# A change to a kernel

A Trainium2 kernel in Tile. Each change is traced through the code before it is run; then its result is given, and at the end why.

## The inputs

From the reference program:

~~~python
kernel_name = 'mk_prb_d2_jaxref_r4_de5c35'
~~~

The reference program's inputs, by name, type and shape:

~~~text
L0_attn_x: float32 [8, 512, 256]
L0_attn_Wq: float32 [256, 1024]
L0_attn_Wk: float32 [256, 1024]
L0_attn_Wv: float32 [256, 1024]
L0_attn_Wproj: float32 [1024, 256]
L0_attn_q_rms_w: float32 [64]
L0_attn_k_rms_w: float32 [64]
L0_attn_omega: float32 [16]
L0_attn_u: float32 [16, 64]
L0_ffn_gate_w: float32 [32, 256]
L0_ffn_gate_b: float32 [32]
L0_ffn_w1: float32 [32, 257, 1024]
L0_ffn_w2: float32 [32, 1025, 256]
L1_attn_W_K: float32 [256, 256]
L1_attn_W_V: float32 [256, 256]
L1_attn_W1: float32 [64, 256]
L1_attn_W2: float32 [256, 64]
L1_attn_m1: float32 [64, 256]
L1_attn_m2: float32 [256, 64]
L1_ffn_router_w: float32 [16, 256]
L1_ffn_router_b: float32 [16]
L1_ffn_w1: float32 [1024, 256]
L1_ffn_b1: float32 [1024]
L1_ffn_w2: float32 [256, 1024]
L1_ffn_b2: float32 [256]
~~~

## The kernel

This version passes the check below. Parts that the changes do not touch are left out, as marked.

~~~python
from contextlib import ExitStack
import concourse.bass as bass
import concourse.tile as tile
from concourse import mybir
from concourse._compat import with_exitstack
from concourse.masks import make_identity
F32 = mybir.dt.float32
BF16 = mybir.dt.bfloat16
AF = mybir.ActivationFunctionType
ALU = mybir.AluOpType
AX = mybir.AxisListType
PSUM = bass.MemoryType.PSUM
# ... lines 13 to 15 left out
NC = C // P
# ... lines 17 to 23 left out
NSP = 3
NSER = 7
E, FH, BPG = 32, 1024, 4
# ... lines 27 to 31 left out
NFC = OUTF // P
# ... lines 33 to 37 left out
    pass
class Op:
    __slots__ = ("eng", "cost", "fn", "deps", "prio", "acq", "rel", "mode", "end", "left", "users",
                 "got", "readers", "last")
class Plan:
    LAT = {"PE": 220, "DVE": 140, "ACT": 140, "POOL": 90, "DMA": 0}
    SWITCH = 96
    SECOND = 57, 104
    def __init__(self, **slots):
        self.ops = []
        self.slots = {k: [(0.0, i) for i in range(n)] for k, n in slots.items()}
        self.tiles = {}
        self.pairs = [[0.0, 0.0] for _ in range(4)]
    def op(self, eng, cost, fn, deps, prio, acq=(), rel=(), mode="F", lat=0):
        o = Op()
        o.eng, o.cost, o.fn, o.prio, o.acq, o.rel, o.mode = eng, cost, fn, prio, acq, rel, mode
        o.deps = list(deps)
        o.end = lat
        self.ops.append(o)
        return o
    def tile(self, r, k=0):
        return self.tiles[r][self.now.got[r][k]]
    def when(self, r):
        if r == "w":
            return sorted((max(p), k) for k, p in enumerate(self.pairs) if None not in p)
        if r == "b":
            return sorted((t, 2 * k + h) for k, p in enumerate(self.pairs)
                          for h, t in enumerate(p) if t is not None)
        return self.slots[r]
    def take(self, r, at):
        if r == "w":
            k = self.when(r)[0][1]
            self.pairs[k] = [None, None]
            return k
        if r == "b":
            def other(k):
                return self.pairs[k // 2][1 - k % 2]
            k = min(self.when(r), key=lambda x: (x[0] > at, other(x[1]) is not None, -(other(x[1]) or 0), x[0]))[1]
            self.pairs[k // 2][k % 2] = None
            return k
        return self.slots[r].pop(0)[1]
    def give(self, r, k, at):
        if r == "w":
            self.pairs[k] = [at, at]
        elif r == "b":
            self.pairs[k // 2][k % 2] = at
        else:
            self.slots[r].append((at, k))
            self.slots[r].sort()
    def emit(self):
        for o in self.ops:
            o.users = []
        for o in self.ops:
            o.left = len(o.deps)
            for d in o.deps:
                d.users.append(o)
        order = sorted(self.ops, key=lambda o: o.prio)
        free = dict.fromkeys(self.LAT, 0.0)
        mode = "F"
        ready = {e: [o for o in order if o.eng == e and not o.left] for e in free}
# ... lines 98 to 103 stand in the diff
            horizon = order[low].prio + self.AHEAD
            best = None
            for e, ops in ready.items():
                pick = None
# ... lines 108 to 114 stand in the diff
                    need = {}
                    for r in o.acq:
                        need[r] = need.get(r, 0) + 1
                    ok = True
                    for r, n in need.items():
                        s = self.when(r)
                        if len(s) < n:
                            ok = False
                            break
                        start = max(start, s[n - 1][0])
                    if ok and e != "PE" and (pick is None or start < pick[0] - 1e-6):
                        pick = (start, o)
                        if start <= free[e]:
                            break
                    if ok and e == "PE":
                        able.append((start, o))
                if able:
                    pick = self.choose(able, free[e], mode)
                if pick and (best is None or pick[0] < best[0]):
                    best = pick
            start, o = best
            cost = o.cost
            if o.eng == "PE":
                if o.mode != mode:
                    cost += self.SWITCH
                    if o.mode == "F":
                        cost += self.SECOND[cost > 700]
                mode = o.mode
            free[o.eng] = start + cost
            o.end += start + cost + self.LAT[o.eng]
            o.got, o.readers, o.last = {}, 0, 0
            for r in o.acq:
                o.got.setdefault(r, []).append(self.take(r, start))
            for r in o.rel:
                k, end = 0, o.end
                if not isinstance(r, str):
                    by, r, k, *n = r
                    by.readers = (by.readers or (n or [1])[0]) - 1
                    by.last = end = max(by.last, end)
                    if by.readers:
                        continue
                    k = by.got[r][k]
                self.give(r, k, end)
            self.now = o
            ready[o.eng].remove(o)
            done.add(id(o))
            left -= 1
            o.fn()
            for x in o.users:
                x.left -= 1
# ... lines 165 to 175 stand in the diff
        can = [o for s, o in able if s <= now + 1e-6]
        alone = mode == "F" and sum(o.mode == "R" for o in can) < 2
        def due(o):
            if o.mode == mode:
                return o.prio - self.SAME
            if "F" not in (o.mode, mode):
                return o.prio - self.OTHER
            return o.prio + self.ALONE * (alone and o.mode == "R")
        best = min(can, key=due)
        return now, best
@with_exitstack
def tile_two_layer_block(
    ctx: ExitStack,
    tc: tile.TileContext,
    x: bass.AP,
    wq: bass.AP,
    wk: bass.AP,
    wv: bass.AP,
    wproj: bass.AP,
    q_rms_w: bass.AP,
    k_rms_w: bass.AP,
    omega: bass.AP,
    u: bass.AP,
    gate_w: bass.AP,
    gate_b: bass.AP,
    ew1: bass.AP,
    ew2: bass.AP,
    a_wk: bass.AP,
    a_w1: bass.AP,
    a_w2: bass.AP,
    router_w: bass.AP,
    router_b: bass.AP,
    f_w1: bass.AP,
    f_b1: bass.AP,
    f_w2: bass.AP,
    f_b2: bass.AP,
    out: bass.AP,
):
    nc = tc.nc
    ctx.enter_context(nc.allow_non_contiguous_dma(reason="small vectors"))
    const = ctx.enter_context(tc.tile_pool(name="const", bufs=1))
    res = ctx.enter_context(tc.tile_pool(name="res", bufs=B))
    ewp = ctx.enter_context(tc.tile_pool(name="ew", bufs=5))
    psum = ctx.enter_context(tc.tile_pool(name="psum", bufs=1, space=PSUM))
    banks = {
        "w": [[psum.tile([P, 512], F32, tag=f"w{k}{h}", name=f"w{k}{h}") for h in range(2)]
              for k in range(4)],
    }
    ident = const.tile([P, P], F32, tag="ident", name="ident")
    make_identity(nc, ident)
    ident16 = const.tile([P, P], BF16, tag="ident16", name="ident16")
    make_identity(nc, ident16)
    later = const.tile([P, T], BF16, tag="later", name="later")
    bst = const.tile([P, NPR, T], BF16, tag="bst", name="bst")
    nhalf = const.tile([P, 8], F32, tag="nhalf", name="nhalf")
    nc.gpsimd.memset(nhalf, -0.5)
    cj = const.tile([P, NT], F32, tag="cj", name="cj")
    nc.gpsimd.iota(cj, pattern=[[-P, NT]], base=MID, channel_multiplier=-1,
                   allow_small_or_imprecise_dtypes=True)
    def rsqrt(pool, src, n, tag):
# ... lines 236 to 249 left out
    with tc.tile_pool(name="pb", bufs=2) as pb, tc.tile_pool(name="pb1", bufs=1) as pb1:
        NU = NPR * NT
# ... lines 252 to 259 left out
        plan.tiles = banks
# ... lines 261 to 265 left out
        def turn_halves(dst, src, one=None, back=False):
# ... lines 267 to 278 left out
        after = mybir.DependencyInfo(mybir.DependencyClass.Sync, mybir.DependencyReason.DATA)
        def cross(dst, lhs, rhs, n, cost, deps, w, acq, rel=()):
            m = Grp()
            def go(part):
                if part == 0:
                    m.outs = dst()
                    m.last = []
                for k in range(n):
                    for i in range(2):
# ... lines 288 to 292 left out
                        if part == 0 and k == n - 1:
                            m.last.append(x.ins.name)
                        if part == 1 and k == 0:
                            tc.add_manual_dep(x.ins, m.seen, after, reason="row halves change")
            a = op("PE", cost, lambda: go(0), deps, w, acq=["w", *acq], mode="R")
            def see():
                x = nc.vector.memset(seen, 0.0)
                m.seen = x.ins.name
                for other in m.last:
                    tc.add_manual_dep(x.ins, other, after, reason="row halves change")
            f = op("DVE", 72, see, [a], w)
            return a, op("PE", cost, lambda: go(1), [f], w, rel=rel, mode="R")
# ... lines 305 to 316 left out
        def row_scales():
# ... lines 318 to 320 left out
            for h in range(2):
                k = slice(h * D, (h + 1) * D)
                for j in range(2):
                    first = NSP * j
                    nc.gpsimd.affine_select(
                        out=rows[k, j, :], in_=rows[k, j, :], compare_op=ALU.is_ge, fill=0.0,
                        base=-first, pattern=[[-2 * NSP, NPR]], channel_multiplier=1,
                    )
                    nc.gpsimd.affine_select(
                        out=rows[k, j, :], in_=rows[k, j, :], compare_op=ALU.is_ge, fill=0.0,
                        base=first + NSP - 1, pattern=[[2 * NSP, NPR]], channel_multiplier=-1,
# ... lines 332 to 346 left out
        op("PE", 4260, warm, (), -30.0, acq=["b"], rel=["b"])
# ... lines 348 to 352 left out
        def load(dst, src, prio, cost=470, acq=(), by="DMA"):
            go = nc.scalar if by == "ACT" else nc.sync
            return op(by, 100 if by == "ACT" else cost, lambda: go.dma_start(dst, src), (), prio,
# ... lines 356 to 373 left out
        v_w = [op("DVE", 70, lambda: nc.vector.tensor_scalar(
            w128[:, 0:1], w128[:, 0:1], D**-0.5, None, ALU.mult), v_w, -9.0)]
# ... lines 376 to 382 left out
        def log1p_steps(z, y, y2, p):
            v = nc.vector
            out = [
                lambda: v.tensor_scalar(y(), z(), 2.0, None, ALU.add),
# ... lines 387 to 391 left out
            for k in range(NSER - 1, -1, -1):
                out.append(lambda k=k: v.scalar_tensor_tensor(
                    p(), p(), 2.0 / (2 * k + 1), (y2 if k else y)(), ALU.add, ALU.mult))
            return out
        oz, oy, oy2 = (om[:, k, :] for k in (1, 2, 3))
        deps = [op("DVE", 86, lambda: nc.vector.scalar_tensor_tensor(
            oz, om[:, 0, :], -1.0, om[:, 0, :], ALU.mult, ALU.min), [v_om], -6.9)]
# ... lines 399 to 401 left out
        deps = [op("DVE", 86, lambda: nc.vector.scalar_tensor_tensor(
            om_sb, om[:, 0, :], 0.0, om_sb, ALU.max, ALU.add), deps, -6.5)]
        v_om = [op("DVE", 86, lambda: nc.vector.tensor_mul(om_sb, om_sb, slope), deps + [v_sl], -6.4,
                   rel=["pr0"])]
# ... lines 406 to 422 left out
        def gate_weights(g, at, behind):
# ... lines 424 to 437 left out
            s = [op("DVE", 334, lambda: nc.vector.tensor_reduce(
                m.un, m.sq[:, :HG], AX.X, ALU.add), [*d, *behind], at + 0.01)]
            d = [op("DVE", 334, lambda: nc.vector.tensor_mul(
                mine, mine, kwb.unsqueeze(1).to_broadcast([P, HG, D])), d, at + 0.015)]
            r = [op("POOL", 1030, lambda: nc.gpsimd.tensor_tensor(m.un, m.un, phalf, ALU.pow),
                    s, at + 0.02)]
            r = [op("DVE", 86, lambda: nc.vector.tensor_scalar(m.un, m.un, U_EPS, None, ALU.max),
                    r, at + 0.03)]
            r = [op("DVE", 86, lambda: nc.vector.reciprocal(m.un, m.un), r, at + 0.04)]
            d = [op("DVE", 598, products, d + s + w_qk[g][:1], at + 0.07)]
            d = [op("DVE", 598, lambda: nc.vector.tensor_reduce(
                m.gw.rearrange("p k h -> p (k h)"), m.sq, AX.X, ALU.add), d, at + 0.08)]
            w_g[g] = [op("DVE", 86, lambda: nc.vector.tensor_mul(
                wvg_sb[:, :, g, GW:], m.gw, m.un.unsqueeze(1).to_broadcast([P, NC, HG])),
                d + r, at + 0.09, rel=["sq"] + (["eh", "gT"] if g == NHG - 1 else []))]
        x_in = {}
        x_T = {}
        def norm_rows(b, at, parts):
# ... lines 456 to 470 left out
            for k, ts in enumerate(parts):
                a_ = at + 0.3 * k
                t0, t1 = ts[0], ts[-1] + 1
                first = -26.0 + k if k < 2 else -23.35
                ld = op("DMA", 470 * len(ts), lambda ts=ts: fetch(ts), (),
                        a_ - 8 if b else first, lat=2000,
# ... lines 477 to 483 left out
                ve = op("DVE", 86, lambda t0=t0, t1=t1: nc.vector.tensor_scalar(
                    m.ve[:, t0:t1], m.mv[:, t0:t1, 1], EPS, None, ALU.add), ag, a_ + 0.02)
# ... lines 486 to 490 left out
                    nb = op("DVE", 86, lambda t0=t0, t1=t1: nc.vector.scalar_tensor_tensor(
                        m.ve[:, t0:t1], m.mv[:, t0:t1, 0], -1.0, m.rs[:, t0:t1],
                        ALU.mult, ALU.mult), [rs], a_ + 0.04)
                for t in ts:
# ... lines 495 to 499 left out
                        xn = op("DVE", 334, lambda t=t: nc.vector.tensor_scalar(
                            m.x[:, t, :], m.x[:, t, :], m.mv[:, t, 0:1], m.rs[:, t : t + 1],
                            ALU.subtract, ALU.mult), [rs], a_ + 0.1)
                    pt = {}
                    def turn(t=t, pt=pt):
                        pt[0] = w_tile()
                        turn_halves(pt[0], m.x[:, t, :])
# ... lines 507 to 512 left out
                    tn = op("PE", 218, turn, [xn], a_ + 0.2, acq=["w"], mode="R")
# ... lines 514 to 531 left out
        tg = op("PE", 150, turn_gw, [v_g, begun], 4.0, acq=["b"], mode="G")
        v_g = op("DVE", 130, lambda: nc.vector.tensor_copy(
            gwT, early.pg[:, : NC * E].rearrange("p (c e) -> p c e", c=NC)), [tg], 4.1, rel=[(tg, "b", 0), "xr"])
# ... lines 535 to 545 left out
        tb = op("PE", 600, turn_eb, [ld], 20.0, acq=["b"], rel=["eh"], mode="G")
        v_eb = op("DVE", 334, lambda: nc.vector.tensor_copy(
            eb1T, early.pe[:, : FH // P * E].rearrange("p (k e) -> p k e", e=E)), [tb], 20.1,
            rel=[(tb, "b", 0)])
        merged = []
        def choose(half, at):
            m = Grp()
            bs = range(half * BPG, (half + 1) * BPG)
            def wide(name):
                return pb.tile([P, T], F32, tag="yT", name=f"{name}_{half}", bufs=NPR * NHG + 3)
            def logits():
                m.lg = b_tile()
                for dc in range(NC):
                    for i, b in enumerate(bs):
# ... lines 560 to 575 left out
            def turn():
                m.pt = b_tile()
                for t in range(NT):
                    nc.tensor.transpose(
                        m.pt[:, t * P : (t + 1) * P], psel[:, half, t * P : (t + 1) * P], ident
                    )
# ... lines 582 to 584 left out
            def merge():
                m.pm = b_tile()
                for t in range(NT):
                    for i, b in enumerate(bs):
# ... lines 589 to 607 left out
            xt = [o for b in bs for two in x_T[b] for o in two]
            d = [op("PE", 1716, logits, xt + [v_g], at, acq=["b"], mode="E")]
            d = [op("ACT", 575, biased, d + v_b, at + 0.1, acq=["yT"], rel=[(d[0], "b", 0)])]
            d = [op("DVE", 598, lambda: nc.vector.tensor_reduce(
                m.nm, m.logit, AX.X, ALU.max, negate=True), d, at + 0.2)]
# ... lines 613 to 618 left out
            d = [op("DVE", 598, lambda: nc.vector.tensor_sub(psel[:, half, :], m.prob, m.rest), d,
                    at + 0.8, rel=["yT"] * 3)]
            d = [op("PE", 436, turn, d, at + 1.0, acq=["b"])]
            d = [op("DVE", 598, out, d, at + 1.1, acq=["yT"], rel=[(d[0], "b", 0)])]
            d = [op("PE", 1720, merge, d, at + 1.3, acq=["b"], rel=["yT"] + ["ew"] * BPG, mode="E")]
            d = [op("DVE", 334, m_out, d, at + 1.4, acq=["xr"], rel=[(d[0], "b", 0)])]
            d = [op("PE", 218, m_turn, d, at + 1.5, acq=["b"], rel=["xr"])]
# ... lines 626 to 640 left out
        def produce(n):
# ... lines 642 to 645 left out
            def project_one(t, w):
# ... lines 647 to 661 left out
                a = op("PE", 1716, q_k, [*x_T[b][t], *w_qk[g]], at + w, acq=["b", "tm"])
                projected.append(a)
                v = op("PE", 876, val, [*x_T[b][t], *w_v[g], *w_g[g]], at + w + 0.01,
# ... lines 665 to 667 left out
            def project_two(t0, w):
# ... lines 669 to 676 left out
                def q_k():
                    two = bank(s.pq)
                    return two
                def val():
                    two = bank(s.pv)
                    return [x[:, : GW + HG] for x in two]
                a0, a = cross(q_k, x_of, lambda k, rows: wqk_sb[rows, k, g, :], NC, 1716,
                              [*x_T[b][t0], *x_T[b][t0 + 1]] + w_qk[g] + vals[-1:], at + w, ["tm"] * 2)
                projected.append(a)
                v0, v = cross(val, x_of, lambda k, rows: wvg_sb[rows, k, g, :], NC, 876,
                              [*x_T[b][t0], *x_T[b][t0 + 1]] + w_v[g] + w_g[g], at + w + 0.01, ["v"] * 2)
                vals.append(v)
                for t in ts:
                    project(t, w + T_W[t - t0], a0, a, v0, v, t > t0)
            def project(t, w, a0, a, v0, v, last, psum="w"):
                cols = slice(t * P, (t + 1) * P)
                def qk_out():
                    s.tm[t] = pb.tile([P, 2 * HG, D], F32, tag="tm", name=f"tm_{n}_{t}")
                    nc.scalar.copy(s.tm[t], s.pq[t].rearrange("p (h d) -> p h d", d=D))
                def square():
                    s.sq[t] = pb.tile([P, 2 * HG, D], F32, tag="sq", name=f"sq_{n}_{t}", bufs=1)
                    nc.scalar.activation(s.sq[t], s.tm[t], AF.Square)
                def v_out():
                    s.v[t] = pb.tile([P, GW], F32, tag="v", name=f"v_{n}_{t}", bufs=2 * NT + 1)
                    nc.scalar.copy(s.v[t], s.pv[t][:, :GW])
                def g_out():
                    if t == 0:
                        s.gl = pb.tile([P, NT * HG], F32, tag="gl", name=f"gl_{n}")
                    nc.vector.tensor_copy(
                        s.gl[:, t * HG : (t + 1) * HG], s.pv[t][:, GW : GW + HG]
                    )
                def total():
                    s.ss[t] = pb.tile([P, 2 * HG], F32, tag="ss", name=f"ss_{n}_{t}")
                    nc.vector.tensor_reduce(s.ss[t], s.sq[t], AX.X, ALU.add)
                def mean():
                    nc.vector.tensor_scalar(s.ss[t], s.ss[t], 1.0 / D, EPS, ALU.mult, ALU.add)
                def root():
                    s.rs[t] = rsqrt(pb, s.ss[t], 2 * HG, "rsqk")
                def scale():
                    nc.vector.tensor_mul(
                        s.tm[t], s.tm[t],
                        s.rs[t].unsqueeze(2).to_broadcast([P, 2 * HG, D]),
                    )
                def g_scale():
                    gl = s.gl[:, t * HG : (t + 1) * HG]
                    nc.vector.tensor_mul(gl, gl, s.rs[t][:, HG:])
                def turn():
                    if t == 0:
                        s.qT = pb.tile([P, NPR, T], F32, tag="qT", name=f"qT_{n}")
                        s.kT = pb.tile([P, NPR, T], F32, tag="kT", name=f"kT_{n}")
                    flat = s.tm[t].rearrange("p h d -> p (h d)")
                    s.pt[t] = w_tile()
                    turn_halves(s.pt[t], flat)
                def q_out(h):
                    nc.scalar.activation(
                        s.qT[:, :, t * P + h * D : t * P + (h + 1) * D],
                        blocks(s.pt[t][h], 2 * NPR)[:, :NPR, :], AF.Copy, scale=w128[:, 0:1],
                    )
                def k_out(h):
                    nc.vector.tensor_scalar(
                        s.kT[:, :, t * P + h * D : t * P + (h + 1) * D],
                        blocks(s.pt[t][h], 2 * NPR)[:, NPR:, :], w128[:, 1:2], None, ALU.mult,
                    )
                cp = op("ACT", 485, qk_out, [a], at + w + 0.05, rel=[(a0, psum, 0)] if last else [])
                sq = op("ACT", 575, square, [cp], at + w + 0.1, acq=["sq"])
                if n == 0 and t == NT - 1:
                    for c in consts[2:]:
                        c.deps.append(sq)
                vo = op("ACT", 272, v_out, [v], at + w + 0.1)
                first = ["gl"] if t == 0 else []
                go = op("DVE", 73, g_out, [v, vo], at + w + 0.1, acq=first, rel=[(v0, psum, 0)] if last else [])
                ss = op("DVE", 598, total, [sq], at + w + 0.2, acq=["ss"], rel=["sq"])
                mn = op("DVE", 77, mean, [ss], at + w + 0.21)
                rt = op("POOL", 1650, root, [mn], at + w + 0.22, acq=["rs"], rel=["ss"])
                tm = op("DVE", 598, scale, [rt], at + w + 0.3)
                gs = op("DVE", 73, g_scale, [rt, go], at + w + 0.31, rel=["rs"])
                first = ["qk"] if t == 0 else []
                tn = op("PE", 436, turn, [tm], at + w + 1.3, acq=["w"] + first, rel=["tm"],
                        mode="R")
                give = [(tn, "w", 0, 2)]
                q0 = op("ACT", 256, lambda: q_out(0), [tn] + v_w, at + w + 1.4)
                k1 = op("DVE", 201, lambda: k_out(1), [tn] + v_w, at + w + 1.4)
                q1 = op("ACT", 256, lambda: q_out(1), [q0, k1], at + w + 1.4, rel=give)
                k0 = op("DVE", 201, lambda: k_out(0), [q0, k1], at + w + 1.4, rel=give)
                s.vo.append(vo)
                s.ready += [q1, k0]
                s.gs.append(gs)
            def gate(w):
                sh = [P, NT * HG]
                def least():
                    s.gz = pb.tile(sh, F32, tag="gz", name=f"gz_{n}")
                    nc.vector.scalar_tensor_tensor(s.gz, s.gl, -1.0, s.gl, ALU.mult, ALU.min)
                def relu():
                    nc.vector.tensor_scalar(s.gl, s.gl, D**-0.5, 0.0, ALU.mult, ALU.max)
                last = op("DVE", 86, least, s.gs, at + w)
                ex = op("ACT", 174, lambda: nc.scalar.activation(
                    s.gz, s.gz, AF.Exp, scale=D**-0.5), [last], at + w + 0.1)
                re = op("DVE", 86, relu, [last], at + w + 0.1)
                def slopes():
                    s.xg = pb.tile([P, 2, NT, HG], F32, tag="xg", name=f"xg_{n}")
                    nc.vector.tensor_mul(
                        s.xg[:, 0], s.gl.rearrange("p (t h) -> p t h", h=HG),
                        om_sb[:, g * HG : (g + 1) * HG].unsqueeze(1).to_broadcast([P, NT, HG]),
                    )
                def series():
                    s.gy, s.gy2, s.gp = (
                        pb.tile(sh, F32, tag=k, name=f"{k}_{n}") for k in ("gy", "gy2", "gp")
                    )
                steps = log1p_steps(lambda: s.gz, lambda: s.gy, lambda: s.gy2, lambda: s.gp)
                first = steps[0]
                steps[0] = lambda: (series(), first())
                steps += [lambda: nc.vector.tensor_add(s.gl, s.gl, s.gp), slopes]
                deps = [ex, re] + v_om
                for i, f in enumerate(steps):
                    deps = [op("DVE", 86, f, deps, at + w + 0.2 + 0.01 * i,
                               rel=["gl"] if f is slopes else [])]
                def offsets():
                    nc.gpsimd.tensor_tensor(
                        s.xg[:, 1], s.xg[:, 0], cj.unsqueeze(2).to_broadcast([P, NT, HG]),
                        ALU.mult,
                    )
                    s.left = s.xg.rearrange("p a t h -> p a (t h)")
                def part(c):
                    for q in range(NPR):
                        rows = gtm.rearrange("p t h d -> p d t h")
                        r0 = 2 * NSP * q + c
                        nc.gpsimd.tensor_copy(
                            rows[:, r0 : r0 + NSP + 1 : NSP],
                            s.left.rearrange("p a (t q h) -> p q a t h", q=NPR, h=2)[:, q],
                        )
                def rest(c):
                    nxt = pb.tile([P, 2, NT * HG], F32, tag=f"xr{c}", name=f"xr{c}_{n}", bufs=1)
                    for q in range(NPR):
                        rows = gtm.rearrange("p t h d -> p d t h")
# ... lines 811 to 823 left out
                def turn():
                    s.gpt = w_tile()
                    turn_halves(s.gpt, gtm.rearrange("p t h d -> p (t h d)"), ident16)
# ... lines 827 to 834 left out
                tn = op("PE", 220, turn, deps, at + w + 1.2, acq=["w"], rel=["gtm"], mode="R")
# ... lines 836 to 838 left out
                s.ready += [o0, o1]
            s.vo, s.ready, s.gs = [], [], []
# ... lines 841 to 848 left out
        def attend(u):
# ... lines 850 to 871 left out
            def most(h):
# ... lines 873 to 875 left out
                nc.vector.tensor_tensor_reduce(
                    m.p[:, h, :], m.sc[h][:, :w], later[:, T - w :], -1.0, BIG,
                    ALU.add, ALU.min, m.nm[:, h : h + 1],
# ... lines 879 to 881 left out
                    m.sums = pb.tile([P, 2], F32, tag="sums", name=f"sums_{u}", bufs=3)
# ... lines 883 to 893 left out
            def turn():
                if c == 0:
                    pp.tri = pb.tile([P, 2, 2, NTRI, D], F32, tag="prT", name=f"prT_{pr}")
                m.pt = w_tile()
                for h in range(2):
                    turn_halves([x[:, h * (i + 1) * D :] for x in m.pt], m.p[:, h, :], back=True)
# ... lines 900 to 902 left out
                if half:
                    nc.scalar.copy(dst, src)
                else:
                    nc.vector.tensor_copy(dst, src)
            last = ["qk", "gT"] if u % NU == NU - 1 else []
            sc = op("PE", 270 * (i + 1), scores, s.ready + consts, u, acq=["w", "hold"], rel=last, mode="R")
            m0 = op("DVE", 130 + 1.034 * w, lambda: most(0), [sc], u + 0.1, acq=["nm", f"pr{i}"])
            m1 = op("DVE", 130 + 1.034 * w, lambda: most(1), [sc, m0], u + 0.11,
                    rel=[(sc, "w", 0), "hold"])
            e0 = op("ACT", 254 + 0.83 * w, lambda: expo(0), [m0], u + 0.2, acq=["sums"])
            e1 = op("ACT", 254 + 0.83 * w, lambda: expo(1), [m1, e0], u + 0.21, rel=["nm"])
            rc = op("DVE", 71, recip, [e0, e1], u + 0.4, acq=["rinv"], rel=["sums"])
            d0 = op("POOL", 238 + 0.85 * w, lambda: divide(0), [rc], u + 0.5)
            d1 = op("POOL", 238 + 0.85 * w, lambda: divide(1), [rc], u + 0.51, rel=["rinv"])
            first = ["prT"] if c == 0 else []
            tn = op("PE", 219 * (i + 1), turn, [d0, d1], u + 1.9, acq=["w"] + first,
                    rel=[f"pr{i}"], mode="R")
            o0 = op("DVE", 69 + 1.034 * w, lambda: out(0), [tn], u + 1.95, rel=[(tn, "w", 0, 2)])
            o1 = op("ACT", 57 + 0.83 * w, lambda: out(1), [tn], u + 1.95, rel=[(tn, "w", 0, 2)])
            pp.copies += [o0, o1]
            if c == NT - 1:
                def values():
                    pp.yp = b_tile()
                    for j in range(NT):
                        for h in range(2):
                            hh = 2 * q + h
                            nc.tensor.matmul(
                                pp.yp[h * D : (h + 1) * D, j * P :],
                                s.v[j][:, hh * D : (hh + 1) * D],
                                pp.tri[:, :, h, j : j + 4 * (NT - 1 - j) + 1 : 4, :].rearrange(
                                    "p a i f -> p i a f"),
                                start=(j == 0), stop=(j == NT - 1),
                            )
                def y_out():
                    yT[pr] = pb.tile([P, T], F32, tag="yT", name=f"yT_{pr}", bufs=NPR * NHG + 3)
                    nc.scalar.copy(yT[pr], pp.yp)
                done = ["prT"] + (["v"] * NT if q == NPR - 1 else [])
                y = op("PE", 2144, values, pp.copies + s.vo, u + 2.5, acq=["b"], rel=done,
                       mode="C")
                pp.yo = op("ACT", 485, y_out, [y], u + 2.6, acq=["yT"], rel=[(y, "b", 0)])
        xl = {}
        def output(b, tp, w):
            nk = H * D // P
            o = Grp()
            ts = range(2 * tp, 2 * tp + 2)
            def load():
                x1.append(res.tile([P, NT, C], F32, tag="res", name=f"x1_{b}"))
                nc.sync.dma_start(x1[b], x[b].rearrange("(t p) c -> p t c", p=P))
            def project():
                o.po = w_tile()
                return [x[:, :C] for x in o.po]
            def add(i):
                t = ts[i]
                nc.vector.tensor_add(x1[b][:, t, :], o.po[i][:, :C], x1[b][:, t, :])
            if tp == 0:
                xl[b] = op("DMA", 2600, load, vals[2 * NHG * b : 2 * NHG * (b + 1)], w - 2, lat=2000)
            p0, po = cross(project,
                           lambda i, k, rows: yT[b * nk + k][rows, ts[i] * P : (ts[i] + 1) * P],
                           lambda k, rows: wp_sb[rows, k, :], nk, 3450,
                           [pair[b * nk + k].yo for k in range(nk)] + [w_p], w, [],
                           ["yT"] * nk if tp else [])
            for i in range(2):
                resid.setdefault(b, []).append(op("DVE", 334, lambda i=i: add(i), [xl[b], po],
                                                  w + 0.1, rel=[(p0, "w", 0)] if i else []))
        ew = {}
        ebias = {}
        def load_stage(m, w):
            g, part = divmod(m, 4)
            def bias():
                ebias[g] = pb.tile([P, C], F32, tag="b2g", name=f"b2g_{g}", bufs=1)
                for q in range(EPG):
                    nc.sync.dma_start(
                        ebias[g][32 * q : 32 * (q + 1), :],
                        ew2[g * EPG + q, FH, :].partition_broadcast(32),
                    )
            def weights(q):
                e = g * EPG + q
                wt = ewp.tile([P, 1024], F32, tag="ew", name=f"ew_{m}_{q}")
                half = part % 2
                if part < 2:
                    nc.sync.dma_start(
                        wt.rearrange("p (c f) -> p c f", c=NC),
                        ew1[e, 0:C, half * 512 : (half + 1) * 512].rearrange(
                            "(c p) f -> p c f", p=P
                        ),
                    )
                else:
                    nc.sync.dma_start(
                        wt.rearrange("p (c f) -> p c f", f=C),
                        ew2[e, half * 512 : (half + 1) * 512, :].rearrange(
                            "(c p) f -> p c f", p=P
                        ),
                    )
                ew[m, q] = wt
            ops = []
            if part == 0:
                ops.append(op("DMA", 200, bias, (), w - 0.1, acq=["eb"], lat=2000))
            for q in range(EPG):
                ops.append(
                    op("DMA", 2600, lambda q=q: weights(q), (), w, acq=["ew"], lat=2000)
                )
            return ops
        def expert(g, when, ahead):
            s = Grp()
            s.pt = {}
            s.po = {}
            held = None
            out_ops = []
            for half in range(2):
                ld = load_stage(4 * g + half, when[half] - ahead)
                def hidden(half=half):
                    m = 4 * g + half
                    if half == 0:
                        s.h = pb.tile([P, FH], F32, tag="eh", name=f"eh_{g}", bufs=1)
                    s.ph = b_tile()
                    for dc in range(NC):
                        for q in range(EPG):
                            nc.tensor.matmul(
                                s.ph[32 * q : 32 * (q + 1), :], mT[:, dc, g * EPG + q, :],
                                ew[m, q][:, dc * 512 : (dc + 1) * 512],
                                start=(dc == 0), stop=(dc == NC - 1),
                            )
                def h_out(half=half):
                    nc.vector.tensor_copy(s.h[:, half * 512 : (half + 1) * 512], s.ph)
                hd = op("PE", 1716, hidden, ld + merged, when[half], acq=["b"] + ["eh"] * (half == 0),
                        rel=["ew"] * EPG, mode="E")
                ho = op("DVE", 598, h_out, [hd], when[half] + 0.1, rel=[(hd, "b", 0)])
                def turn(half=half):
                    if half == 0:
                        s.hT = pb.tile(
                            [P, FH // P, EPG, 32], F32, tag="ehT", name=f"ehT_{g}", bufs=1
                        )
                    s.pt[half] = b_tile()
                    for c in range(4):
                        k = half * 4 + c
                        nc.tensor.transpose(
                            s.pt[half][:, c * P : (c + 1) * P], s.h[:, k * P : (k + 1) * P], ident
                        )
# ... lines 1041 to 1053 left out
                out_ops.append((ho, turn, bias, gelu))
            acts = []
            for half, (ho, turn, bias, gelu) in enumerate(out_ops):
                tn = op("PE", 436, turn, [out_ops[0][0], out_ops[1][0]], when[2] + 0.01 * half,
# ... lines 1058 to 1060 left out
            for half, (ho, turn, bias, gelu) in enumerate(out_ops):
                gl.append(op("ACT", 586 + 1283 * (1 - half), gelu, acts, when[2] + 0.1 + 0.01 * half))
            prev = []
            for half in range(2):
# ... lines 1065 to 1078 left out
                dn = op("PE", 1716, down, ld + gl, when[3 + half], acq=["b"],
# ... lines 1080 to 1090 left out
        for n in range(NIT):
            produce(n)
            if n == 0:
                begun.deps += grp[0].ready
# ... lines 1095 to 1107 left out
        at = NIT * NU - 26.0
# ... lines 1109 to 1113 left out
        def c_load(name, fn, w, cost):
            def go():
                raw[name] = stage(name)
                fn(raw[name])
            return op("DMA", cost, go, (), w, acq=["ew"], lat=2000)
# ... lines 1119 to 1193 left out
        def turned(cost, fn, deps, w, eng, ecost, out, odeps=(), rel=()):
            box = []
            def go():
                box.append(b_tile())
                fn(box[0])
            a = op("PE", cost, go, deps, w, acq=["b"], rel=rel)
            return op(eng, ecost, lambda: out(box[0]), [a, *odeps], w + 0.1, rel=[(a, "b", 0)])
# ... lines 1201 to 1237 left out
        def turn3(pt):
            r4 = raw["raw4"]
            for k in range(NC):
                nc.tensor.transpose(
                    pt[:, k * HD1 : (k + 1) * HD1], r4[:HD1, k * P : (k + 1) * P],
                    ident[:HD1, :HD1],
                )
            for k in range(NC):
                nc.tensor.transpose(
                    pt[:, c0 + k * NBLK : c0 + (k + 1) * NBLK],
                    r4[:NBLK, C + k * P : C + (k + 1) * P], ident[:NBLK, :NBLK],
                )
            nc.tensor.transpose(
                pt[:, c1 : c1 + NFC], r4[:NFC, 2 * C : 2 * C + P], ident[:NFC, :NFC]
            )
        def out3(pt):
            nc.vector.tensor_copy(cw.aw1T, pt[:, :c0].rearrange("p (c f) -> p c f", c=NC))
            nc.vector.tensor_copy(
                cw.rwT[:, :, :NBLK], pt[:, c0:c1].rearrange("p (c f) -> p c f", c=NC)
            )
            nc.vector.tensor_copy(cw.b1T, pt[:, c1 : c1 + NFC])
        w_s = turned(600, turn3, [l_4], at + 8.0, "DVE", 600, out3, [c_sm])
        def turn4(pt):
            nc.tensor.transpose(pt[:, :P], raw["raw3"][:, NC * C : NC * C + NC * HD1], ident)
        def out4(pt):
            for h in range(2):
                for k in range(NC):
                    nc.vector.tensor_copy(
                        cw.aw2T[h * HD1 : (h + 1) * HD1, k * P : (k + 1) * P],
                        pt[k * HD1 : (k + 1) * HD1, :P],
                    )
        w_a = turned(110, turn4, [l_3], at + 8.2, "DVE", 1000, out4, [c_sm])
        def foldw(pt):
            for dc in range(NC):
                for k in range(NC):
                    nc.tensor.matmul(
                        pt[:, dc * HD1 : (dc + 1) * HD1],
                        raw["raw3"][:, k * C + dc * P : k * C + (dc + 1) * P], cw.aw1T[:, k, :],
                        start=(k == 0), stop=(k == NC - 1),
                    )
        w_f = turned(900, foldw, [l_3, w_s, w_a], at + 9.0, "DVE", 300, lambda pt: nc.vector.tensor_copy(
            cw.fold, pt[:, : NC * HD1].rearrange("p (c f) -> p c f", c=NC)), rel=["ew"])
        joined = {}
        def combine(half, tp, w):
            m = Grp()
            bs = range(half * BPG, (half + 1) * BPG)
            def go():
                m.t = [w_tile(k) for k in range(2)]
                for k in range(2):
                    t = 2 * tp + k
                    for i in range(BPG):
                        rows = slice(i * E, (i + 1) * E)
                        nc.tensor.matmul(
                            m.t[i // 2][i % 2][:, k * C : (k + 1) * C],
                            psel[rows, half, t * P : (t + 1) * P], o_all[rows, half, :],
                            start=True, stop=True,
                        )
            def add(i):
                xb = x1[bs[i]][:, 2 * tp : 2 * tp + 2, :].rearrange("p t c -> p (t c)")
                nc.vector.tensor_add(xb, m.t[i // 2][i % 2], xb)
            deps = experts_out + [o for b in bs for o in resid[b]]
            a = op("PE", 900, go, deps, w, acq=["w"] * 2, mode="Q")
            for i, b in enumerate(bs):
                joined.setdefault(b, []).append(
                    op("DVE", 598, lambda i=i: add(i), [a], w + 0.1 + 0.01 * i,
                       rel=[(a, "w", i // 2)] if i % 2 else []))
        for tp in range(2):
            combine(0, tp, NIT * NU - 12.0 + tp)
        for tp in range(2):
            combine(1, tp, NIT * NU + CU + tp)
        hA = wqk_sb.rearrange("p a g w -> p (a g w)").rearrange("p (k t) -> p k t", t=T)
        def second(b, w):
            s = Grp()
            even = b % 2 == 0
            held = ["ew"] * 2 if even else ["qk"]
            def norm_tiles():
                s.st = pb.tile([P, NT, nc.vector.BN_STATS_DIM], F32, tag="ast", name=f"cst_{b}")
                s.mv = pb.tile([P, NT, nc.vector.BN_AGGR_DIM], F32, tag="amv", name=f"cmv_{b}")
                s.ve = pb.tile([P, NT], F32, tag="ave", name=f"cve_{b}")
                s.rs = pb.tile([P, NT], F32, tag="ars", name=f"crs_{b}")
                if even:
                    s.xn = stage(f"xn2_{b}").rearrange("p (t c) -> p t c", c=C)
                    s.xT = stage(f"xT2_{b}").rearrange("p (c t) -> p c t", t=T)
                else:
                    s.xn = pb.tile([P, NT, C], F32, tag="kT", name=f"xn2_{b}")
                    s.xT = pb.tile([P, NC, T], F32, tag="qT", name=f"xT2_{b}")
            d = [op("DVE", 1, norm_tiles, joined[b], w, acq=[*held, "ln"])]
            ag = []
            for t in range(NT):
                st = op("DVE", 334, lambda t=t: nc.vector.bn_stats(s.st[:, t, :], x1[b][:, t, :]),
                        d, w + 0.01 * t)
                ag.append(op("DVE", 86, lambda t=t: nc.vector.bn_aggr(s.mv[:, t, :], s.st[:, t, :]),
                             [st], w + 0.01 * t))
            ve = op("DVE", 86, lambda: nc.vector.tensor_scalar(
                s.ve, s.mv[:, :, 1], EPS, None, ALU.add), ag, w + 0.05)
            rs = op("POOL", 1030, lambda: nc.gpsimd.tensor_tensor(
                s.rs, s.ve, nhalf[:, :NT], ALU.pow), [ve], w + 0.06)
            xn, bias2 = [], []
            for t in range(NT):
                xn.append(op("DVE", 334, lambda t=t: nc.vector.tensor_scalar(
                    s.xn[:, t, :], x1[b][:, t, :], s.mv[:, t, 0:1], s.rs[:, t : t + 1],
                    ALU.subtract, ALU.mult), [rs], w + 0.1 + 0.01 * t,
                    rel=["ln"] if t == NT - 1 else []))
                bias2.append(op("POOL", 600, lambda t=t: nc.gpsimd.tensor_tensor(
                    x1[b][:, t, :], x1[b][:, t, :], cw.b2, ALU.add), [xn[t], c_ve], w + 2.0 + t))
            xT = []
            for dc in range(NC):
                def turn(pt, dc=dc):
                    for t in range(NT):
                        nc.tensor.transpose(
                            pt[:, t * P : (t + 1) * P], s.xn[:, t, dc * P : (dc + 1) * P], ident
                        )
                def out(pt, dc=dc):
                    if dc:
                        nc.scalar.copy(s.xT[:, dc, :], pt)
                    else:
                        nc.vector.tensor_copy(s.xT[:, dc, :], pt)
                xT.append(turned(436, turn, xn, w + 0.5 + 0.1 * dc, "ACT" if dc else "DVE",
                                 485 if dc else 598, out))
            def logits(pt):
                for dc in range(NC):
                    for q in range(NT):
                        nc.tensor.matmul(
                            pt[32 * q : 32 * (q + 1), :P], cw.rwT[:, dc, :],
                            s.xT[:, dc, q * P : (q + 1) * P],
                            start=(dc == 0), stop=(dc == NC - 1),
                        )
            def biased(pt):
                s.lt = pb.tile([P, P], F32, tag="clt", name=f"clt_{b}", bufs=1)
                nc.vector.tensor_scalar(s.lt, pt[:, :P], cw.rb, None, ALU.add)
# ... lines 1368 to 1371 left out
            a = op("PE", 440, lg_go, xT + [w_s], w + 1.0, acq=["b"], mode="E")
# ... lines 1373 to 1377 left out
            a = pl = op("PE", 109, lg_turn, [a], w + 1.3, acq=["b"], rel=["clt"])
# ... lines 1379 to 1385 left out
            a = op("DVE", 170, lambda: nc.vector.tensor_sub(
                s.lg, lgv(), s.mx.unsqueeze(2).to_broadcast([P, NT, NBLK])), [a], w + 1.41,
                rel=[(pl, "b", 0)])
            a = op("ACT", 200, lambda: nc.scalar.activation(s.lg, s.lg, AF.Exp), [a], w + 1.42)
            a = op("DVE", 170, lambda: nc.vector.tensor_reduce(s.sm, s.lg, AX.X, ALU.add), [a], w + 1.43)
            a = op("DVE", 160, lambda: nc.vector.reciprocal(s.sm, s.sm), [a], w + 1.44)
            a = op("DVE", 170, lambda: nc.vector.tensor_mul(
                s.pp[:, :, :NBLK], s.lg, s.sm.unsqueeze(2).to_broadcast([P, NT, NBLK])), [a], w + 1.45)
            a = [op("DVE", 110, lambda t=t: nc.vector.max(s.m8[:, t, :], s.pp[:, t, :NBLK]), [a],
                    w + 1.46) for t in range(NT)]
            a = op("DVE", 160, lambda: nc.vector.tensor_copy(
                s.v8[:, :, :TOPK], s.m8[:, :, :TOPK]), a, w + 1.47)
            a = [op("DVE", 110, lambda t=t: nc.vector.match_replace(
                s.rp[:, t, :], s.v8[:, t, :], s.pp[:, t, :], -16.0), [a], w + 1.48) for t in range(NT)]
            off = op("DVE", 160, lambda: nc.vector.tensor_scalar(
                cw.off[b % 2][:, :, :NBLK], s.rp[:, :, :NBLK], 0.0, None, ALU.is_ge), [*a, c_mk],
                w + 1.49, acq=["off"], rel=["rt"])
# ... lines 1403 to 1427 left out
            a = op("PE", 230, m_go, [off], w + 2.5, acq=["b"], rel=["off"])
            mk = op("ACT", 485, lambda: out5(boxm[0]), [a], w + 2.6, acq=["v"], rel=[(a, "b", 0)])
            pa = op("PE", 900, narrow, xT + [w_f], w + 3.0, acq=["b"], mode="C")
# ... lines 1431 to 1433 left out
            for kp in range(NFC // 2):
# ... lines 1435 to 1459 left out
                last = [*held, "v"] if kp == NFC // 2 - 1 else []
                a = op("PE", 2 * (4 * 429 + 214), hidden, xT + w_1 + [mk, pa], w + 3.5 + 0.8 * kp,
                       acq=["w", "hold"], rel=last)
# ... lines 1463 to 1467 left out
            for t in range(2):
# ... lines 1469 to 1494 left out
                go = op("PE", 430, start, [gl, w_a, *hid], w + 7.0 + 1.8 * t, acq=["w"],
                       rel=["v"] if t else [], mode="R")
                for h in range(2):
                    done = (["hA"] if even else ["yT"] * NFC) if t and h else []
                    a = op("PE", NFC * 430, lambda h=h, f=down: f(h), [go] + w_2,
                           w + 7.01 + 1.8 * t + 0.9 * h, rel=done)
                    o = op("DVE", 334, lambda h=h, f=out: f(h), [a] + bias2,
                           w + 7.1 + 1.8 * t + 0.9 * h, acq=["v"], rel=[(go, "w", 0)] if h else [])
# ... lines 1503 to 1507 left out
        eng = {mybir.EngineType.PE, mybir.EngineType.DVE, mybir.EngineType.Activation,
               mybir.EngineType.Pool}
        with tc.manual_schedule(engines=eng):
# ... lines 1511 to 1539 left out
~~~

## The check

Each version is built for the chip and then run in the instruction-level simulator with its race detector on. The run must end, and the outputs must be finite and agree with the reference within bounds. A version can fail by a data race, a semaphore race, a deadlock, NaN or inf, wrong values, a read of memory that it has not written, or a refusal by the build. The simulator fills memory that was never written with NaN and refuses most reads of bytes that still belong to an earlier tile. Tile gives a tile its slot at its first write; tiles of one tag take their slots in the order in which the code first writes them, while other ready work may be reordered; a deadlock over slots is found when the kernel is built.

## Change 1, to the kernel above

~~~diff
--- before.py
+++ after.py
@@ -98,6 +98,11 @@
         left = len(order)
         done = set()
         low = 0
+        def turn(o):
+            gives = any(not isinstance(r, str) for r in o.rel)
+            return o.prio - self.RELIEF * (gives and o.eng != "PE")
+        for ops in ready.values():
+            ops.sort(key=turn)
         while left:
             while id(order[low]) in done:
                 low += 1
@@ -108,7 +113,7 @@
                 able = []
                 for o in ops:
                     if o.prio > horizon:
-                        break
+                        continue
                     start = free[e]
                     for d in o.deps:
                         start = max(start, d.end)
@@ -165,11 +170,12 @@
                 if not x.left:
                     q = ready[x.eng]
                     k = len(q)
-                    while k and q[k - 1].prio > x.prio:
+                    while k and turn(q[k - 1]) > turn(x):
                         k -= 1
                     q.insert(k, x)
         self.end = max(o.end for o in order)
     AHEAD = 12.0
+    RELIEF = 0.3
     SAME, OTHER, ALONE = 0.5, 0.5, 0.0
     def choose(self, able, free, mode):
         now = max(free, min(s for s, _ in able))
~~~

### Trace

1. The diff, hunk by hunk.
 - Hunk 1 defines `turn(o)`: `o.prio` minus `RELIEF` when `o.rel` holds a tuple and the engine is not PE. The initial ready lists are sorted by it.
 - Hunk 2 turns `break` into `continue` at the horizon test.
 - Hunk 3 inserts newly ready ops by `turn` and sets `RELIEF = 0.3`.
 - No tile, tag, shape, index or explicit dependency changes. What changes is the order in which `o.fn()` traces instructions, and when `give` hands back "w" pairs and "b" banks.

2. Is `continue` needed and safe? The lists are no longer sorted by `prio`, so an op past the horizon can precede one inside it. Skipping it reaches the others. The unfinished `order[low]` fixes the horizon, so it is never skipped itself. This hunk closes.

3. Can an op run before its explicit dependencies? An op enters `ready` only at `if not x.left`, and its start is raised to `d.end`. Explicit edges hold. What remains is order that rested on `prio` alone.

4. Evacuations with counted readers: `give = [(tn, "w", 0, 2)]` goes on both q1 and k0, and both depend on q0 and k1. `by.readers` goes 2, 1, 0, so the pair returns after the second, in either order. In `attend`, o0 and o1 also carry count 2. m1 releases `(sc, "w", 0)` alone but has m0 in its deps. These close by count or by edge.

5. Evacuations without a count. In `output`: `op("DVE", 334, lambda i=i: add(i), [xl[b], po], w + 0.1, rel=[(p0, "w", 0)] if i else [])`. Both adds share deps and priority w+0.1. Before the change the tie kept add(0) first. Now `turn` gives add(0) w+0.1 and add(1) w-0.2, so add(1) goes first. Its tuple has no n, so `by.readers` is 1-1 = 0 and the pair is given back at add(1)'s end, with add(0) still to read `o.po[0]`.
 If add(0) follows directly it starts at +334, while the pair is free at 334+140 = +474, so it is traced before a new owner. Any intervening DVE op with a lower key, such as another relieved one, can remove that margin.

6. `combine` has the same form with four readers: `w + 0.1 + 0.01 * i` and `rel=[(a, "w", i // 2)] if i % 2 else []`. Keys now, relative to w:
 - i=0: 0.10
 - i=1: 0.11-0.30 = -0.19
 - i=2: 0.12
 - i=3: 0.13-0.30 = -0.17

 With all deps met, the DVE order is add(1), add(3), add(0), add(2). With DVE at time 0 and nothing between:
 - add(1) runs 0 to 598, and pair 0 is given at 598+140 = 738.
 - add(3) runs 598 to 1196, and pair 1 is given at 1336.
 - add(0) starts at 1196 and add(2) at 1794.

 Pair 0 is thus free in the plan 458 ns before add(0) starts, and pair 1 is free 458 ns before add(2).

7. Does anything keep a PE op out of that gap? `emit` picks the smallest start across engines. A PE op needing "w" whose earliest pair is pair 0 can start at 738; that is below 1196, so its `fn` is traced before add(0). `take` asks only for the earliest free pair, and no edge from add(0) to the new owner exists. There are four pairs, and `combine` takes two with `acq=["w"] * 2`. Scores, turns and `cross` all ask for "w" around `NIT * NU - 12.0`, and "b" ops can take halves of a returned pair too.

8. What would the machine then do? The banks are allocated once, as `psum.tile(... tag=f"w{k}{h}")`, so no newer tile owns those bytes. Tile derives its waits from traced order: the new matmul waits for earlier accesses, and add(0) waits for that matmul. Everything is ordered, so there is no race and no bank collision. add(0) adds scores or projections into `x1`, finite and wrong, in place of the expert output.

9. Other order that rested on priority: `go` for t=0 creates `s.gl`, and the last `go` of a two-tile group is relieved. `cp` of the last tile likewise releases `(a0, psum, 0)` with no edge from the other `cp`. Whether they swap depends on `T_W`, whose lines are left out. Nothing is concluded there.

10. Slot starvation: `y_out` acquires "yT", relieved by 0.3. There are 7 slots and one batch needs 4 before `output` releases them, so a batch still completes. The printed lines show no deadlock.

11. Weighing. The inverted order in `combine` follows whenever its four adds are ready together, and it occurs four times; `output` adds sixteen two-reader cases. Theft needs a PE op to choose the returned pair inside the gap, which is likely under this contention though not proven for a given schedule. The forecast is finite wrong values from sums read out of reused PSUM banks; a build-time error from step 9 is a lesser possibility.

Verdict before the run: it gives wrong values (chance of passing: 14 in 100).

### Result

The version failed with a data race.

~~~text
PsumBankConflict: PSUM bank conflict (core 0): PE WRITE(w10_69) and the earlier PE WRITE(w10_69) both use PSUM bank 2, partitions 0-31, and nothing orders them: the earlier instruction is PE instruction #1609 and engine PE is only synchronized with PE instructions through #1594. PSUM collision: two Tensor Engine matmuls from different row tiles (stationary operands at SBUF partitions 64 and 0, tiling mode 64x128) write the same PSUM bank quadrant (partitions 0-127 and 0-127) without ordering. The PE array runs different row tiles of one tiling mode concurrently; on trn2 this is NRT error 1004 (PSUM_COLLISION) at 4 or more fp32 columns per matmul and silently wrong sums at 1-2 columns.
Prior Instruction I-3446 :  PE Matmult out=[dt.float32@w10_69_set:[[512, 128], [1, 256]]] in=[dt.float32@wp_sb_93_set+132864:[[2048, 64], [1, 256]], dt.float32@yT_7_2653_set+33024:[[512, 64], [1, 128]]] start_tensor_calc=False stop_tensor_calc=True tile_size=(64, 128) tile_position=(64, 0) 
Current Instruction I-3483 :  PE Matmult out=[dt.float32@w10_69_set:[[512, 128], [1, 64]]] in=[dt.bfloat16@ident16_80_set:[[128, 64], [1, 64]], dt.bfloat16@gtm_107_set:[[512, 64], [1, 128]]] start_tensor_calc=True stop_tensor_calc=True tile_size=(64, 128) tile_position=(0, 0) ldweights=False 
~~~

## Trying a fix

Step 5 found this. In `w10_69`, I-3446 is `output`'s row-64 projection and I-3483 a row-0 gate turn from `gtm`. The relieved `add(1)` returned the pair before `add(0)` was traced, so no read separates them. Every reader must count or precede release; steps 6 and 9 name its siblings.

~~~diff
--- before.py
+++ after.py
@@ -744,5 +744,7 @@
                         blocks(s.pt[t][h], 2 * NPR)[:, NPR:, :], w128[:, 1:2], None, ALU.mult,
                     )
-                cp = op("ACT", 485, qk_out, [a], at + w + 0.05, rel=[(a0, psum, 0)] if last else [])
+                both = psum == "w"
+                cp = op("ACT", 485, qk_out, [a], at + w + 0.05,
+                        rel=[(a0, psum, 0, 1 + both)] if last or both else [])
                 sq = op("ACT", 575, square, [cp], at + w + 0.1, acq=["sq"])
                 if n == 0 and t == NT - 1:
@@ -751,5 +753,6 @@
                 vo = op("ACT", 272, v_out, [v], at + w + 0.1)
                 first = ["gl"] if t == 0 else []
-                go = op("DVE", 73, g_out, [v, vo], at + w + 0.1, acq=first, rel=[(v0, psum, 0)] if last else [])
+                go = op("DVE", 73, g_out, [v, vo], at + w + 0.1, acq=first,
+                        rel=[(v0, psum, 0, 1 + both)] if last or both else [])
                 ss = op("DVE", 598, total, [sq], at + w + 0.2, acq=["ss"], rel=["sq"])
                 mn = op("DVE", 77, mean, [ss], at + w + 0.21)
@@ -970,5 +973,5 @@
             for i in range(2):
                 resid.setdefault(b, []).append(op("DVE", 334, lambda i=i: add(i), [xl[b], po],
-                                                  w + 0.1, rel=[(p0, "w", 0)] if i else []))
+                                                  w + 0.1, rel=[(p0, "w", 0, 2)]))
         ew = {}
         ebias = {}
@@ -1306,5 +1309,6 @@
             for i, b in enumerate(bs):
                 joined.setdefault(b, []).append(
-                    op("DVE", 598, lambda i=i: add(i), [a], w + 0.1 + 0.01 * i,
+                    op("DVE", 598, lambda i=i: add(i),
+                       [a] + (joined[bs[i - 1]][-1:] if i % 2 else []), w + 0.1 + 0.01 * i,
                        rel=[(a, "w", i // 2)] if i % 2 else []))
         for tp in range(2):
~~~

A pair now returns only after both adds or both projection copies are traced, so a DVE or ACT read stands between its PE owners. `combine` uses edges because its two pairs would share one `readers` counter. The relief stays. Risks are the left-out callers of `project`, which likely pass "b" with one reader, unprinted evacuations with the same slip, and a changed plan that starves a slot. A pass is more likely than not. Chance of passing: 73 in 100.

The patched version passed the check.

The run confirms that the patched version builds, ends and agrees with the reference; it was not run on a chip. The counts and edges cure the early release and keep `RELIEF`. In `combine` each odd add gives up running before its predecessor. The `project` hunk rests on left-out lines, and no hunk was tested alone. In `second`, `rel=[(go, "w", 0)] if h else []` still relies on priorities 0.9 apart, against a relief of 0.3; a release with a count of 2 on both of its evacuations would remove that reliance (not run, and their bodies are left out).

## Why change 1 failed

The rule is Tile's: two TensorE instructions on one bank get queue order only, which does not separate different row tiles of one tiling mode. The Trainium skill's PSUM page reports error 1004 for such writes at four or more columns, so a chip could be harmed if the two overlap in time; add(0) would also read the overwritten bank. Before the change, equal priority kept add(0) first, so both reads stood between the two owners' writes.

The trace in hindsight. Steps 5 to 7 hold and decide, but step 8 went wrong: "Everything is ordered, so there is no race and no bank collision." It assumed that traced order between two PE writes becomes a wait. The printed `cross` shows otherwise: it runs `nc.vector.memset(seen, 0.0)` and adds Sync dependencies with the reason "row halves change" between its halves. A new owner starting at row 0 after the second half needs equal separation. That would have given the bank collision before the run.

Wrong values would also follow on this path (not run), but the collision is met at the write, before add(0).

Step 10 is false as well: the message's `wp_sb` row of 2048 with 256 columns gives nk=8 per batch, so "one batch needs 4" fails, and "7 slots" had no printed support.

The second place, `combine`, is likely a fault too (not run alone); the patched version lacks it, since each odd add depends on its predecessor.

To carry over. When a planner change reorders the readers of a PSUM bank, check that the slot is released only after all of them. If no read, no other wait and no explicit drain or draining barrier stands between two matmuls of different row tiles of one tiling mode that write the same bank and partitions, expect a bank collision, because queue order does not separate them.
